# A change to a kernel

A Trainium2 kernel in raw Bass. Each change is traced through the code before it is run; then its result is given, and at the end why.

## The inputs

The reference program's inputs, by name, type and shape:

~~~text
x: float32 [16, 256, 256]
ctx_2048: float32 [16, 256, 512]
mask_BxS2_if0: int32 [16, 256]
mask_BxS2_fk1: float32 [16, 256]
g_xattn: float32 [2]
g_ffn: float32 [2]
L0_xattn_W_in: float32 [256, 256]
L0_xattn_b_in: float32 [256]
L0_xattn_g_res: float32 [256]
L0_xattn_g_init: float32 [512]
L0_ffn_cn_w1: float32 [256, 256]
L0_ffn_cn_b1: float32 [256]
L0_ffn_cn_w2: float32 [256, 128]
L0_ffn_cn_b2: float32 [128]
L0_ffn_cn_w3: float32 [128, 64]
L0_ffn_cn_b3: float32 [64]
L0_ffn_cn_w4: float32 [64, 1]
L0_ffn_cn_b4: float32 [1]
L0_ffn_gc_w1: float32 [256, 128]
L0_ffn_gc_b1: float32 [128]
L0_ffn_gc_w2: float32 [128, 64]
L0_ffn_gc_b2: float32 [64]
L0_ffn_gc_w3: float32 [64, 1]
L0_ffn_gc_b3: float32 [1]
L0_ffn_adaptive_range: float32 [1]
L1_xattn_W_src: float32 [512, 512]
L1_xattn_b_src: float32 [512]
L1_xattn_W_tgt: float32 [256, 256]
L1_xattn_b_tgt: float32 [256]
L1_xattn_W_out: float32 [256, 512]
L1_xattn_b_out: float32 [256]
L1_ffn_U1: float32 [256, 64]
L1_ffn_V1: float32 [64, 1024]
L1_ffn_b1: float32 [1024]
L1_ffn_U2: float32 [1024, 64]
L1_ffn_V2: float32 [64, 256]
L1_ffn_b2: float32 [256]
~~~

## The kernel

This version passes the check below. Parts that the changes do not touch are left out, as marked.

~~~python
import math
from contextlib import ExitStack
import numpy as np
import concourse.bass as bass
from concourse import mybir
F32 = mybir.dt.float32
F32R = mybir.dt.float32r
I32 = mybir.dt.int32
BF16 = mybir.dt.bfloat16
ALU = mybir.AluOpType
ACT = mybir.ActivationFunctionType
AXIS = mybir.AxisListType
P = 128
B, S, D, DC = 16, 256, 256, 512
TILES = B * S // P
TS = S // P
DK = D // P
FK = DC // P
GROUP = 512
GT = GROUP // P
HALF = GROUP // 2
NG = B * S // GROUP
HEADS, HD = 8, 32
QH = 4
# ... lines 25 to 45 left out
SCALE = 1.0 / math.sqrt(HD)
PARTS = 4
# ... lines 48 to 60 stand in the diff
    return 0 <= p < PAIRS and p % PAIR_ROUND < 2
def leaves(p):
# ... lines 63 to 78 left out
def need(eng, sem, count):
    if isinstance(count, int) and count <= 0:
        return
    eng.wait_ge(sem, count)
def need_alone(eng, sem, count, passed):
    if isinstance(count, int):
        return need(eng, sem, count)
    eng.wait_ge(sem, count)
    eng.sem_inc(passed, 1)
# ... lines 88 to 95 left out
def over_batches(eng, body):
    for b in range(HEAD):
        body(b, b % 2)
    with eng.Fori(HEAD // 2, B // 2 - 1) as i:
        body(2 * i, 0)
        body(2 * i + 1, 1)
    for b in range(B - 2, B):
# ... lines 103 to 110 stand in the diff
    return isinstance(b, int) and b == n - 1
def is_at(b, n):
    return isinstance(b, int) and b == n
def is_first(b):
    return isinstance(b, int) and b == 0
def build(nc, x, ctx_in, lens, mask, g_xattn, g_ffn, w_in, b_in, g_res, g_init,
# ... lines 117 to 122 left out
    with ExitStack() as whole:
        def sb(name, shape, dt=F32, stack=whole):
            return stack.enter_context(nc.sbuf_tensor(name, shape, dt))
        def sem(name):
            return whole.enter_context(nc.semaphore(name))
        banks = whole.enter_context(nc.psum_tensor("bank", [P, 8, 512], F32))
        bank = [banks[:, i, :] for i in range(8)]
# ... lines 130 to 132 left out
        ident = sb("ident", [P, P])
# ... lines 134 to 150 left out
        bk_col = sb("bk_col", [P, DK])
        bq_col = sb("bq_col", [P, DK])
# ... lines 153 to 239 left out
        with ExitStack() as st:
            sb("raw_first", [P, 74 * KB // 4], F32, st)
            wsrc_raw = sb("wsrc_raw", [P, FK, DC], F32, st)
            wtgt_raw = sb("wtgt_raw", [P, DK, D], F32, st)
# ... lines 244 to 255 stand in the diff
            c_xnTq = sb("c_xnTq", [P, DK, S], F32, st)
            c_kT = sb("c_kT", [P, DK, S], F32, st)
            c_qT = sb("c_qT", [P, DK, S], F32, st)
# ... lines 259 to 267 stand in the diff
            d_xn = [sb(f"d_xn{s}", [P, GT, D], F32, st) for s in range(2)]
            d_pT = [sb("d_pT0", [P, GROUP], F32R, st)]
            sb("c_last", [P, 72 * KB // 4], F32, st)
# ... lines 271 to 286 left out
        s_passed = sem("waits_passed")
# ... lines 288 to 302 left out
        b_back, b_x2 = sem("b_result_in_psum"), sem("b_x_updated")
# ... lines 304 to 306 left out
        c_xn_ok, c_ctxT_ps, c_ctxT_ok, c_xnT_ps, c_xnTq_ok, c_xnT_ok = (sem("c_" + n) for n in (
            "xn_ready", "ctxT_in_psum", "ctxT_copied", "xnT_in_psum", "xnTq_copied", "xnT_copied"))
        c_k_ps, c_k_ok, c_q_ps, c_q_ok, c_v_ps, c_vraw, c_v_ok = (sem("c_" + n) for n in (
# ... lines 310 to 320 stand in the diff
        s_v1, d_phi = sem("v1_parts_ready"), sem("d_lowrank_high_ready")
        d_xn_ok, d_xT_ps, d_xT_ok, d_p_ps, d_p_ok, d_h_ps, d_h_ok = (sem("d_" + n) for n in (
# ... lines 323 to 326 left out
            "bias_added", "stored"))
        def column(v):
# ... lines 329 to 334 stand in the diff
            (gres_row[:], g_res.rearrange("(c p) -> c p", p=P)),
            (win_raw[:], w_in.rearrange("(c p) e -> p c e", p=P)),
# ... lines 337 to 346 stand in the diff
        ]
        loads_b = [
# ... lines 349 to 367 left out
        weight_turns = ([(wsrc_raw, o, f, wsrcT) for f in range(FK) for o in range(FK)]
                        + [(wtgt_raw, o, f, wtgtT) for f in range(DK) for o in range(DK)]
                        + [(wout_raw, o, f, woutT) for f in range(2 * DK) for o in range(DK)])
        WT_BANKS = len(weight_turns) // 4
        WT_AT = {7: range(0, 2), 8: range(2, 4), 9: range(4, WT_BANKS)}
# ... lines 373 to 382 stand in the diff
            sp.dma_start(lens_i[:], lens).then_inc(s_lens, 16)
            def weights_in(loads, done):
                for dst, src in loads:
                    sp.dma_start(dst, src, allow_slow_non_contiguous=True).then_inc(done, 16)
            def x_in(i, first, last):
                sp.dma_start(x_sb[:, TS * first:TS * last, :].rearrange("p (b k) d -> p b k d", k=TS),
                             x_dram[first:last].rearrange("b p k d -> p b k d")).then_inc(s_x_in[i], 16)
            def stream_a(b):
                need(sp, a_u_ok, b - CTXS + 1)
                need(sp, a_ssqd, b - CTXS + 1)
                sp.dma_start(a_ctx[b % CTXS][:], ctx_dram[b]).then_inc(a_ctx_in[b % CTXS], 16)
# ... lines 394 to 409 left out
            sp.wait_ge(a_out_ps, 10)
            weights_in(loads_c, s_wc)
            weights_in(loads_d, s_wd)
            sp.wait_ge(a_out_ps, B)
# ... lines 414 to 443 stand in the diff
                             .rearrange("p (c k) d -> p c k d", k=TS)).then_inc(d_stored, 16)
            def store_half(n, half):
                sp.wait_ge(d_y_ok, 2 * n + half + 1)
                sp.dma_start(out_dram[n][:, half:half + 1], x_sb[:, GT * n + TS * half:GT * n + TS * (half + 1), :]
# ... lines 448 to 452 left out
            sp.wait_ge(d_stored, 16 * (NG + 1))
        @block.gpsimd
        def _(pool):
            nc.gpsimd.memset(ident[:], 0.0).then_inc(s_zero, 1)
# ... lines 457 to 480 left out
            def next_stats(b, s, tiles, mv, tmp, nstat, npre, nnext, count):
                need_alone(pool, nstat, count, s_passed)
                nc.gpsimd.tensor_scalar(tmp[:], mv[:, :, 1], LN_EPS, None, ALU.add).then_inc(npre, 1)
                nc.gpsimd.tensor_copy(mu[:, bass.ds(tiles * b, tiles)], mv[:, :, 0]).then_inc(nnext, 1)
                need(pool, npre, count)
                nc.gpsimd.tensor_tensor(rstd[:, bass.ds(tiles * b, tiles)], tmp[:],
                                        neg_half[:, 0:tiles], ALU.pow).then_inc(nnext, 1)
            def scales_a(b):
# ... lines 489 to 496 left out
                nc.gpsimd.tensor_scalar(a_tmp[r][:, TS:2 * TS], a_ssq[r][:], 1.0 / DC, RMS_EPS,
                                        ALU.mult, ALU.add).then_inc(a_pre, 1)
# ... lines 499 to 501 left out
                nc.gpsimd.tensor_tensor(a_off[r][:], a_neg[r][:], a_scl[r][:, 0:TS], ALU.mult).then_inc(a_scale, 1)
# ... lines 503 to 510 left out
            def bias_a(b):
                pool.wait_ge(a_xs_ok, b + 1)
                xb = x_sb[:, TS * b:TS * (b + 1), :]
                nc.gpsimd.tensor_tensor(xb, xb, bin_b[:].unsqueeze(1).to_broadcast([P, TS, D]),
                                        ALU.add).then_inc(a_xb, 1)
# ... lines 516 to 545 left out
            def bias_c(b):
                need(pool, c_xn_ok, b + 1)
                xb = x_sb[:, bass.ds(TS * b, TS), :]
                nc.gpsimd.tensor_tensor(xb, xb, bout_b[:].unsqueeze(1).to_broadcast([P, TS, D]),
                                        ALU.add).then_inc(c_xb, 1)
            def split_k(b):
                need_alone(pool, c_k_ok, b + 1, s_passed)
                need_alone(pool, c_stack_in, 16 * STACK_DMAS * b, s_passed)
                nc.gpsimd.tensor_copy(c_parts[:, K_HI, :, :], c_kT[:]).then_inc(c_k_split, 1)
                need(pool, c_k_split, 2 * b + 1)
                nc.gpsimd.tensor_tensor(c_parts[:, K_LO, :, :], c_kT[:], c_parts[:, K_HI, :, :].bitcast(F32),
                                        ALU.subtract).then_inc(c_k_split, 1)
            def split_q(b):
                need(pool, c_qhi_ok, b + 1)
                nc.gpsimd.tensor_tensor(c_parts[:, Q_LO, :, :], c_qT[:], c_parts[:, Q_HI, :, :].bitcast(F32),
# ... lines 561 to 567 stand in the diff
                    split_q(b + 1)
# ... lines 569 to 577 left out
            def split_v1():
                pool.wait_ge(s_wd, 16 * len(loads_d))
                pool.wait_ge(b_x2, NG)
                nc.gpsimd.tensor_copy(v1_hi[:], v1_sb[:]).then_inc(s_v1, 1)
                pool.wait_ge(s_v1, 1)
                nc.gpsimd.tensor_tensor(v1_lo[:], v1_sb[:], v1_hi[:].bitcast(F32), ALU.subtract).then_inc(s_v1, 1)
# ... lines 584 to 589 left out
            pool.wait_ge(c_k_split, 4)
# ... lines 591 to 593 left out
            def bias_d(n, s):
                need(pool, d_xn_ok, n + 1)
                xb = x_sb[:, bass.ds(GT * n, GT), :]
                nc.gpsimd.tensor_tensor(xb, xb, b2_b[:].unsqueeze(1).to_broadcast([P, GT, D]),
                                        ALU.add).then_inc(d_xb, 1)
            over_pairs(pool, NG, bias_d)
        @block.scalar
        def _(act):
            def weights_turned(slot):
                for t in WT_AT.get(slot, ()):
                    raw, _, f, turned = weight_turns[4 * t]
                    act.wait_ge(s_wT_ps, t + 1)
                    rows = 512 // turned.shape[2]
                    nc.scalar.activation(turned[:, f:f + rows, :],
                                         bank[6 + t % 2][:].rearrange("p (f o) -> p f o", f=rows), ACT.Copy,
                                         scale=SCALE if raw is wtgt_raw else 1.0).then_inc(s_wT, 1)
# ... lines 610 to 654 left out
            def layer4_b(p, u):
                act.wait_ge(b_ps[3], 2 * p + u + 1)
                need(act, b_upd, 2 * (p - 1) + u + 1)
                nc.scalar.activation(b_tt[u][:], bank[u][:], ACT.Tanh, bias=cb4[:], scale=0.5).then_inc(b_ok[3], 1)
# ... lines 659 to 695 left out
            nc.scalar.copy(gres_col[:], bank[7][:, 4:4 + DK]).then_inc(s_gate, 1)
            act.wait_ge(s_gate, 2)
            for c in range(DK):
                op = nc.scalar.activation(winT[:, c, :], bank[5][:, c * D:(c + 1) * D], ACT.Copy,
                                          scale=gres_col[:, c:c + 1])
# ... lines 701 to 783 left out
            def high_q(b):
                need(act, c_q_ok, b + 1)
                need(act, c_stack_in, 16 * STACK_DMAS * b)
                nc.scalar.copy(c_parts[:, Q_HI, :, :], c_qT[:]).then_inc(c_qhi_ok, 1)
            def xnTq_c(b, src=5):
                need(act, c_xnT_ps, b + 1)
                need(act, c_q_ps, b)
                need(act, c_xnT_ok, b)
                nc.scalar.copy(c_xnTq[:].rearrange("p c t -> p (c t)"), bank[src][:]).then_inc(c_xnTq_ok, 1)
            def xnT_c(b, s):
# ... lines 794 to 814 stand in the diff
                nc.scalar.copy(c_upT[s][:, hg, :], bank[6][:, hg * S:(hg + 1) * S]).then_inc(c_up_ok, 1)
            def v_c(b, s):
                need(act, c_vraw, b + 1)
                need(act, c_up_ps, 2 * (b - 1))
                for k in range(TS):
                    op = nc.scalar.activation(c_v[s][:, k, :], c_vb[:, k, :], ACT.Copy,
                                              scale=mask_col[:, bass.ds(b, 1), k])
                op.then_inc(c_v_ok, 1)
            def xnT_d(n, c):
                need(act, d_xT_ps, 2 * n + 2 - c)
# ... lines 825 to 840 stand in the diff
                before_last = is_at(b, B - 2)
# ... lines 842 to 866 stand in the diff
                    xnT_d(0, 1)
                    xnT_d(0, 0)
                update_c(b, s, 0)
# ... lines 870 to 878 left out
            high_q(0)
            xnT_c(0, 0)
            slot_b(PAIRS)
            ctxT_c(1, 1, 1)
# ... lines 883 to 890 stand in the diff
                m = 4 * n + j
# ... lines 892 to 908 left out
        def _(pe):
            mm = nc.tensor.matmul
# ... lines 911 to 997 left out
            def layer4_b(p):
                pe.wait_ge(b_ok[2], p + 1)
                need(pe, b_ok[0], 4 * min(p + 1, PAIRS - 1) + 2)
                for u in range(2):
                    rows = slice(u * D // 4, (u + 1) * D // 4)
                    mm(bank[u][:], cw4[rows, :], b_h3[rows, :], start=True, stop=True).then_inc(b_ps[3], 1)
# ... lines 1004 to 1177 left out
            def xnT_c(b, s, dst=5):
                need(pe, c_xn_ok, b + 1)
                need(pe, c_ctxT_ok, 2 * b + 1)
                for c in range(DK):
                    for k in range(TS):
                        op = nc.tensor.transpose(bank[dst][:, c * S + k * P:c * S + (k + 1) * P],
                                                 c_xn[s][:, k, c * P:(c + 1) * P], ident[:])
                op.then_inc(c_xnT_ps, 1)
            def v_c(b, s, k):
                if k == 0:
                    need(pe, c_k_ok, b + 1)
                for f in range(FK):
                    op = mm(bank[4][:, k * D:(k + 1) * D], c_ctxT[s][:, f, k * P:(k + 1) * P],
                            wsrcT[:, f, D:2 * D], start=f == 0, stop=f == FK - 1)
                if k == TS - 1:
                    op.then_inc(c_v_ps, 1)
            def q_c(b, s, dst=5):
                need(pe, c_xnTq_ok, b + 1)
                for m in range(DK):
                    for c in range(DK):
                        op = mm(bank[dst][:, m * S:(m + 1) * S], wtgtT[:, c, m * P:(m + 1) * P],
# ... lines 1199 to 1241 stand in the diff
                        h = QH * hg + j
                        op = mm(bank[6][j * HD:(j + 1) * HD, hg * S:(hg + 1) * S],
                                c_v[s][:, q, h * HD:(h + 1) * HD], c_pT[hg][:, j, q * S:(q + 1) * S],
                                start=q == 0, stop=q == TS - 1)
                op.then_inc(c_up_ps, 1)
# ... lines 1247 to 1250 left out
            def out_begin(b, s):
                need(pe, c_xnT_ok, b + 1)
                need(pe, c_x3, b)
                for f in range(DK):
                    out_part(s, 0, f)
            def out_c(b, s):
# ... lines 1257 to 1260 left out
                op.then_inc(c_out_ps, 1)
            def xnT_d(n, c):
                need(pe, d_xn_ok, n + 1)
                if c == 0:
                    pe.wait_ge(c_vraw, B)
                    need(pe, d_p_ok, n)
                else:
                    pe.wait_ge(c_q_ok, B)
                    need(pe, d_xT_ok, 2 * n - 1)
                    need(pe, d_y_ok, 2 * (n - LEAD - 1))
                for k in range(GT):
                    op = nc.tensor.transpose(bank[4 + c][:, k * P:(k + 1) * P],
                                             d_xn[n % 2][:, k, c * P:(c + 1) * P], ident[:])
                op.then_inc(d_xT_ps, 1)
            def lowrank_d(n):
                if n == 0:
                    pe.wait_ge(s_wd, 16 * len(loads_d))
                need(pe, d_xT_ok, 2 * n + 2)
                for c in range(DK):
                    for half in range(2):
                        op = mm(bank[4][half * RANK:(half + 1) * RANK, 0:HALF], u1_sb[:, c, :],
                                d_xnT[n % 2][:, c, half * HALF:(half + 1) * HALF], start=c == 0, stop=c == DK - 1)
# ... lines 1283 to 1299 stand in the diff
                if last:
# ... lines 1301 to 1331 stand in the diff
                if is_at(b, B - 2):
                    xnT_d(0, 1)
                    xnT_d(0, 0)
                update_c(b, s, 0)
# ... lines 1336 to 1349 left out
            pe.wait_ge(b_x2, NG - 2)
            ctxT_c(1, 1, 1)
            ctxT_c(1, 1, 0)
            back_b(NG - 2)
            k_c(1, 1)
            xnT_c(1, 1)
# ... lines 1356 to 1364 stand in the diff
                for e in range(2):
                    mm(bank[2 * (j % 2) + e][:], v1_hi[:, 2 * j + e, :], d_pT[n % LEAD][:], start=True, stop=False)
                    op = mm(bank[2 * (j % 2) + e][:], v1_lo[:, 2 * j + e, :], d_pT[n % LEAD][:],
# ... lines 1368 to 1378 left out
            def out_d(n, s):
                if n == 0:
                    pe.wait_ge(c_x3, B)
# ... lines 1382 to 1389 left out
            def body_d(n):
# ... lines 1391 to 1400 left out
                if n + LEAD < NG:
                    lowrank_d(n + LEAD)
                if n > 0:
                    out_d(n - 1, 1 - n % 2)
# ... lines 1405 to 1413 stand in the diff
            out_d(NG - 1, 1)
        @block.vector
        def _(dve):
# ... lines 1417 to 1423 left out
            v.tensor_tensor_scan(bound[:], ones_row[:], lens_f[:], -1.0, ALU.mult, ALU.add).then_inc(s_bchain, 1)
            dve.wait_ge(s_bchain, 3)
            v.tensor_scalar(wrap[:], bound[:], 0.0, float(S), ALU.is_lt, ALU.mult).then_inc(s_vconst, 1)
            dve.wait_ge(s_vconst, 2)
            v.tensor_tensor(bound[:], bound[:], wrap[:], ALU.add).then_inc(s_bchain, 1)
# ... lines 1429 to 1492 left out
            def rows(t, count):
# ... lines 1494 to 1502 left out
            def constants_b():
                dve.wait_ge(s_wb, 16 * len(loads_b))
                v.tensor_copy(cw4[:], cw4_col[:].to_broadcast([P, P])).then_inc(s_vconst, 1)
                v.tensor_copy(gw3[:], gw3_col[:].to_broadcast([D // 4, P])).then_inc(s_vconst, 1)
                v.tensor_scalar(cb4[:], cb4[:], 0.5, None, ALU.mult).then_inc(s_vconst, 1)
                v.tensor_scalar(gb3[:], gb3[:], 0.5, None, ALU.mult).then_inc(s_vconst, 1)
                v.tensor_scalar(k_tt[:], arange[:], sgn[:], 0.3, ALU.mult, ALU.mult).then_inc(s_vconst, 1)
                v.tensor_scalar(k_gt[:], arange[:], sgn[:], 0.7, ALU.mult, ALU.mult)
                v.tensor_scalar(k_one[:], sgn[:], 0.1, None, ALU.mult).then_inc(s_vconst, 1)
                dve.wait_ge(s_vconst, 8)
            def constants_c():
                dve.wait_ge(s_wc, 16 * len(loads_c))
                v.tensor_scalar(neg_row[:], neg_row[:], 0.0, MASKED, ALU.is_equal, ALU.mult).then_inc(s_neg, 1)
                v.tensor_scalar(bq_col[:], bq_col[:], SCALE, None, ALU.mult).then_inc(s_scaled, 1)
                v.tensor_scalar(bout_b[:], bout_b[:], gates[:, 2:3], None, ALU.mult).then_inc(s_scaled, 1)
                v.tensor_scalar(b2_b[:], b2_b[:], gates[:, 3:4], None, ALU.mult).then_inc(s_scaled, 1)
                dve.wait_ge(s_scaled, 5)
            def offset_b(p):
# ... lines 1521 to 1525 left out
                v.tensor_scalar(b_kb[:, four], b_gt[:, four], k_gt[:], k_one[:], ALU.mult, ALU.add).then_inc(b_kbok, 1)
                dve.wait_ge(b_kbok, entered_before(p) + 1)
            def update_b(p, u):
# ... lines 1529 to 1539 left out
                v.tensor_tensor(b_o[lane][:, 1, :], b_o[lane][:, 1, :], b_t1[u][:], ALU.subtract).then_inc(b_upd, 1)
            def x_b(n):
# ... lines 1542 to 1545 left out
                op.then_inc(b_x2, 1)
            def stats_b(n):
                g = n % 2
                dve.wait_ge(b_x2, n + 1)
# ... lines 1550 to 1560 left out
            v.tensor_tensor_scan(patch[:], ones_row[:], bank[1][0:B, 0:S], -1.0, ALU.mult, ALU.add).then_inc(s_bchain, 1)
# ... lines 1562 to 1569 left out
            v.tensor_scalar(ginit_b[:], ginit_b[:], math.exp(LOGP), None, ALU.mult).then_inc(s_scaled, 1)
            v.tensor_scalar(bin_b[:], bin_b[:], gates[:, 0:1], None, ALU.mult).then_inc(s_scaled, 1)
# ... lines 1572 to 1644 left out
            def biased(dst, src_bank, col, b, ps, ok, used, use_count):
                need(dve, ps, b + 1)
                need(dve, used, use_count)
                for m in range(DK):
                    op = v.scalar_tensor_tensor(dst[:, m, :], src_bank[:, m * S:(m + 1) * S], col[:, m:m + 1],
                                                mask_b[:, bass.ds(b, 1), :].rearrange("p o t -> p (o t)"),
                                                ALU.add, ALU.mult)
                op.then_inc(ok, 1)
            def v_c(b, src=4):
                need(dve, c_v_ps, b + 1)
# ... lines 1655 to 1683 stand in the diff
                xb = x_sb[:, bass.ds(TS * b, TS), :].rearrange("p k d -> p (k d)")
                v.scalar_tensor_tensor(xb, bank[7][:], gates[:, 2:3], xb, ALU.mult, ALU.add).then_inc(c_x3, 1)
                next_moments(b, s, c_nbn, c_nstat, c_next, c_x3)
# ... lines 1687 to 1694 left out
            def lowrank_d(n):
                need(dve, d_p_ps, n + 1)
                need(dve, d_h_ps, 4 * (n - LEAD + 1))
                parts = [slice(half * RANK, (half + 1) * RANK) for half in range(2)]
                tokens = [slice(half * HALF, (half + 1) * HALF) for half in range(2)]
                pT = d_pT[n % LEAD]
                for half in range(2):
                    op = v.tensor_copy(pT[parts[half], tokens[half]], bank[4][parts[half], 0:HALF])
                op.then_inc(d_phi, 1)
                need(dve, d_phi, n + 1)
                for half in range(2):
                    op = v.tensor_tensor(pT[parts[1 - half], tokens[half]], bank[4][parts[half], 0:HALF],
# ... lines 1707 to 1766 stand in the diff
                    biased(c_kT, bank[4], bk_col, b + 2, c_k_ps, c_k_ok, c_k_split, 2 * (b + 2))
# ... lines 1768 to 1777 left out
            biased(c_qT, bank[7], bq_col, 0, c_q_ps, c_q_ok, c_qlo_ok, 0)
            biased(c_kT, bank[6], bk_col, 0, c_k_ps, c_k_ok, c_k_split, 0)
            slot_b(PAIRS)
# ... lines 1781 to 1789 stand in the diff
                need(dve, d_q_ps, 4 * n + 4)
# ... lines 1791 to 1831 left out
~~~

## The check

Each version is built for the chip and then run in the instruction-level simulator with its race detector on. The run must end, and the outputs must be finite and agree with the reference within bounds. A version can fail by a data race, a semaphore race, a deadlock, NaN or inf, wrong values, a read of memory that it has not written, or a refusal by the build. The simulator fills memory that was never written with NaN and refuses most reads of bytes that still belong to an earlier tile.

## Change 1, to the kernel above

~~~diff
--- before.py
+++ after.py
@@ -48,13 +48,13 @@
 Q_LO, Q_HI, K_HI, K_LO = range(PARTS)
 GCOL = 8
 MASK_ROW = 3 * HD
-STACK_DMAS = 3 * QH + 1
+STACK_DMAS = 7
+SHIFTS = 2
 LEAD = 2
 HEAD = 6
 KB = 1024
 MASKED = -1e30
 OUT_BANK = (7, 5)
-ASIDE = 2 * B - 3
 def group_of(p, u):
     return NG // 2 * (p // PAIR_ROUND) + 2 * (p % 2) + u
 def enters(p):
@@ -103,8 +103,6 @@
         body(b, b % 2)
 def enters_late(b):
     return NG // 2 + b - 1 if isinstance(b, int) and 1 <= b <= NG // 2 else None
-def turned_bank(n, j):
-    return (5, 7)[j % 2] if isinstance(n, int) and n == ASIDE else j
 def beyond(b, n):
     return isinstance(b, int) and b >= n
 def is_last(b, n):
@@ -244,12 +242,20 @@
             wout_raw = sb("wout_raw", [P, DK, 2 * D], F32, st)
         with ExitStack() as st:
             sb("c_first", [P, 4 * KB + KB // 2], F32, st)
-            c_p = [sb(f"c_p{h}", [P, TS, QH, S], F32, st) for h in range(2)]
+            c_junk = sb("c_junk", [P, TS, QH, S], BF16, st)
+            c_nmx = [sb(f"c_nmx{h}", [P, TS, QH], F32, st) for h in range(2)]
+            c_sum = [sb(f"c_sum{h}", [P, TS, QH], F32, st) for h in range(2)]
+            c_ln = [sb(f"c_ln{h}", [P, TS, QH], F32, st) for h in range(2)]
+            c_inv = [sb(f"c_inv{h}", [P, TS, QH], F32, st) for h in range(2)]
+            c_fix = [sb(f"c_fix{h}", [P, TS, QH], F32, st) for h in range(2)]
+            c_shift = [sb(f"c_shift{h}", [P, TS, SHIFTS, QH], F32R, st) for h in range(2)]
+            c_rows = [sb(f"c_rows{h}", [SHIFTS * QH, S], F32R, st) for h in range(2)]
+            sb("c_second", [P, 9 * KB // 4 + 3 * KB // 8 - 16], F32, st)
             c_pT = [sb(f"c_pT{h}", [P, QH, TS * S], F32, st) for h in range(2)]
             c_xnT = [sb(f"c_xnT{s}", [P, DK, S], F32, st) for s in range(2)]
             c_upT = [sb(f"c_upT{s}", [P, DK, S], F32, st) for s in range(2)]
-            c_stack = [None, sb("c_stack1", [MASK_ROW + 1, 2, QH, DK, S], F32R, st)]
-            c_stack[0] = sb("c_stack0", [MASK_ROW + 1, 2, QH, DK, S], F32R, st)
+            c_stack = [None, sb("c_stack1", [MASK_ROW + 1 + SHIFTS, 2, QH, DK, S], F32R, st)]
+            c_stack[0] = sb("c_stack0", [MASK_ROW + 1 + SHIFTS, 2, QH, DK, S], F32R, st)
             c_ctx = [sb(f"c_ctx{s}", [P, TS, DC], F32, st) for s in range(2)]
             c_ctxT = [sb(f"c_ctxT{s}", [P, FK, S], F32, st) for s in range(2)]
             c_xn = [sb(f"c_xn{s}", [P, TS, D], F32, st) for s in range(2)]
@@ -259,9 +265,6 @@
             c_parts = sb("c_parts", [P, PARTS, DK, S], F32R, st)
             c_v = [sb(f"c_v{s}", [P, TS, D], F32, st) for s in range(2)]
             c_vb = sb("c_vb", [P, TS, D], F32, st)
-            c_nmx = [sb(f"c_nmx{h}", [P, TS, QH], F32, st) for h in range(2)]
-            c_sum = [sb(f"c_sum{h}", [P, TS, QH], F32, st) for h in range(2)]
-            c_inv = [sb(f"c_inv{h}", [P, TS, QH], F32, st) for h in range(2)]
         with ExitStack() as st:
             v1_hi = sb("v1_hi", [P, F // P, P], F32R, st)
             v1_lo = sb("v1_lo", [P, F // P, P], F32R, st)
@@ -310,11 +313,13 @@
             "kT_in_psum", "kT_ready", "qT_in_psum", "qT_ready", "v_in_psum", "v_biased", "v_ready"))
         c_k_split, c_qhi_ok, c_qlo_ok, c_stack_in = (sem("c_" + n) for n in (
             "k_parts_ready", "q_high_ready", "q_low_ready", "stacks_in"))
-        c_s_ps, c_mx_ok, c_p_ok, c_inv_ok, c_pn_ok = (sem("c_" + n) for n in (
-            "scores_in_psum", "max_ready", "probs_ready", "inverse_sums_ready", "probs_normalised"))
+        c_s_ps, c_mx_ok, c_sum_ok, c_ln_ok, c_inv_ok = (sem("c_" + n) for n in (
+            "scores_in_psum", "max_ready", "sums_ready", "log_sums_ready", "inverse_sums_ready"))
+        c_fixed, c_shift_hi, c_shift_ok, c_rows_ps, c_rows_ok, c_rows_in = (sem("c_" + n) for n in (
+            "shift_chain", "shift_high_ready", "shift_parts_ready", "shift_rows_in_psum", "shift_rows_ready", "shift_rows_in"))
         s_neg, s_ones = sem("mask_rows_ready"), sem("stack_ones_ready")
-        c_pT_ps, c_pT_act, c_pT_dve, c_up_ps, c_up_ok, c_out_ps, c_xb, c_x3 = (sem("c_" + n) for n in (
-            "probsT_in_psum", "even_probsT_copied", "odd_probsT_copied", "update_in_psum",
+        c_sT_ps, c_pT_ok, c_up_ps, c_up_ok, c_out_ps, c_xb, c_x3 = (sem("c_" + n) for n in (
+            "scoresT_in_psum", "probsT_ready", "update_in_psum",
             "update_copied", "out_in_psum", "bias_added", "x_updated"))
         c_nbn, c_nstat, c_npre, c_next = (sem("c_" + n) for n in (
             "next_bn", "next_moments", "next_chain", "next_stats_ready"))
@@ -329,6 +334,8 @@
             return v.rearrange("(c p) -> p c", p=P)
         def row_on_all(v):
             return v.partition_broadcast(P)
+        def heads_mixed(v):
+            return v.rearrange("(j d) o -> d j o", d=HD)
         loads_a = [
             (gates_row[:, 0:4:2], g_xattn.rearrange("(o c) -> o c", o=1)),
             (gates_row[:, 1:4:2], g_ffn.rearrange("(o c) -> o c", o=1)),
@@ -337,10 +344,14 @@
         ]
         rows_a = [(ginit_b[:], row_on_all(g_init[0:D])), (bin_b[:], row_on_all(b_in))]
         loads_c = [
-            (wsrc_raw[:], w_src.rearrange("(c p) f -> p c f", p=P)),
-            (wtgt_raw[:], w_tgt.rearrange("(c p) f -> p c f", p=P)),
+            *((wsrc_raw[:, c, :], heads_mixed(w_src[c * P:(c + 1) * P])) for c in range(DK)),
+            (wsrc_raw[:, DK:FK, :], w_src[D:2 * D].rearrange("(c p) f -> p c f", p=P)),
+            *((wtgt_raw[:, c, :], heads_mixed(w_tgt[c * P:(c + 1) * P])) for c in range(DK)),
             (wout_raw[:], w_out.rearrange("(c p) f -> p c f", p=P)),
-            (bk_col[:], column(b_src[0:D])), (bq_col[:], column(b_tgt)),
+            *((bk_col[:, c:c + 1], heads_mixed(b_src[c * P:(c + 1) * P].rearrange("(p o) -> p o", o=1)))
+              for c in range(DK)),
+            *((bq_col[:, c:c + 1], heads_mixed(b_tgt[c * P:(c + 1) * P].rearrange("(p o) -> p o", o=1)))
+              for c in range(DK)),
             (mask_b[:], mask.partition_broadcast(P)),
             (mask_col[:], mask.rearrange("b (k p) -> p b k", p=P)), (neg_row[:], mask),
             (bout_b[:], row_on_all(b_out)), (b2_b[:], row_on_all(b2)), (bv_b[:], row_on_all(b_src[D:2 * D])),
@@ -373,10 +384,6 @@
         assert WT_BANKS == 7
         def scores(tc):
             return banks[:, 2 * tc:2 * tc + 2, :].rearrange("p i (j t) -> p (i j) t", t=S)
-        def scores_free(eng, b, hg):
-            n = QH // 2 * (2 * b + hg)
-            need(eng, c_pT_act, n)
-            need(eng, c_pT_dve, n)
         block = whole.enter_context(nc.Block())
         @block.sync
         def _(sp):
@@ -414,30 +421,46 @@
             def stream_c(b, s):
                 need(sp, c_ctxT_ps, 2 * (b - 1))
                 sp.dma_start(c_ctx[s][:], ctx_dram[b]).then_inc(c_ctx_in[s], 16)
-            def stack_c(b, s):
-                if isinstance(b, int) and b == 1:
+            def sides_c(b, s, side, firsts):
+                for c, part in enumerate(firsts):
+                    sp.dma_start(
+                        c_stack[s][c * HD:(c + 1) * HD, side, :, :, :].rearrange("p j g t -> p j (g t)").bitcast(F32),
+                        c_parts[:, part, :, :].rearrange("p g t -> p (g t)").bitcast(F32)).then_inc(c_stack_in, 16)
+            def keys_c(b, s):
+                if b == 1:
                     sp.wait_ge(b_ok[3], 2 * PAIRS)
-                need_alone(sp, c_k_split, 2 * b + 2, s_passed)
-                need_alone(sp, c_qlo_ok, b + 1, s_passed)
-                need_alone(sp, c_s_ps, 2 * TS * (b - 1), s_passed)
-                for c, (first, step) in enumerate(((Q_HI, K_HI - Q_HI), (Q_LO, K_HI - Q_LO), (Q_HI, K_LO - Q_HI))):
-                    for j in range(QH):
-                        sp.dma_start(
-                            c_stack[s][c * HD:(c + 1) * HD, :, j, :, :].rearrange("p a g t -> p a (g t)").bitcast(F32),
-                            c_parts[j * HD:(j + 1) * HD, first:first + step + 1:step, :, :]
-                            .rearrange("p a g t -> p a (g t)").bitcast(F32)).then_inc(c_stack_in, 16)
+                need(sp, c_k_split, 2 * b + 2)
+                need(sp, c_sT_ps, 2 * TS * (b - 1))
+                sides_c(b, s, 1, (K_HI, K_HI, K_LO))
+            def queries_c(b, s):
+                need(sp, c_qlo_ok, b + 1)
+                sides_c(b, s, 0, (Q_HI, Q_LO, Q_HI))
+                if b < 2:
+                    sp.wait_ge(s_ones, b + 1)
                 sp.dma_start(
                     c_stack[s][MASK_ROW:MASK_ROW + 1, 1, :, :, :].rearrange("p j g t -> p (j g) t").bitcast(F32),
                     neg_row[b:b + 1, :].unsqueeze(1).to_broadcast([1, QH * DK, S])).then_inc(c_stack_in, 16)
-            def body_stack(b, s):
-                stack_c(b, s)
-                if not beyond(b + 2, B):
-                    stream_c(b + 2, s)
+            def rows_c(b, s, hg):
+                sp.wait_ge(c_rows_ok, 2 * b + hg + 1)
+                sp.dma_start(c_stack[s][MASK_ROW + 1:MASK_ROW + 1 + SHIFTS, 0, :, hg, :].bitcast(F32),
+                             c_rows[hg][:].bitcast(F32)).then_inc(c_rows_in, 16)
             stream_c(0, 0)
             stream_c(1, 1)
             sp.wait_ge(s_neg, 1)
+            keys_c(0, 0)
+            queries_c(0, 0)
+            stream_c(2, 0)
             for b in range(B):
-                body_stack(b, b % 2)
+                if b > 0:
+                    rows_c(b - 1, 1 - b % 2, 1)
+                if b + 1 < B:
+                    keys_c(b + 1, 1 - b % 2)
+                rows_c(b, b % 2, 0)
+                if b + 1 < B:
+                    queries_c(b + 1, 1 - b % 2)
+                if b + 3 < B:
+                    stream_c(b + 3, 1 - b % 2)
+            rows_c(B - 1, 1, 1)
             def store(n, s):
                 need(sp, d_y_ok, 2 * (n + 1))
                 sp.dma_start(out_dram[n], x_sb[:, bass.ds(GT * n, GT), :]
@@ -561,7 +584,8 @@
                                         ALU.subtract).then_inc(c_qlo_ok, 1)
             def ones_c(s, before, count):
                 pool.wait_ge(before, count)
-                nc.gpsimd.memset(c_stack[s][MASK_ROW:MASK_ROW + 1, 0, :, :, :].bitcast(F32), 1.0).then_inc(s_ones, 1)
+                nc.gpsimd.memset(c_stack[s][MASK_ROW:MASK_ROW + 1 + SHIFTS, :, :, :, :].bitcast(F32), 1.0)\
+                    .then_inc(s_ones, 1)
                 pool.wait_ge(s_ones, s + 1)
             def body_c(b, s):
                 if not is_last(b, B):
@@ -794,21 +818,31 @@
                 need(act, c_xnTq_ok, b + 1)
                 need(act, c_out_ps, b - 1)
                 nc.scalar.copy(c_xnT[s][:], c_xnTq[:]).then_inc(c_xnT_ok, 1)
-            def exps_c(b, hg, tc):
+            def sums_c(b, hg, tc):
                 n = 2 * b + hg
                 need(act, c_mx_ok, TS * n + tc + 1)
-                need(act, c_pT_ps, QH * (n - 1))
+                need(act, c_shift_ok, n - 1)
                 for j in range(QH):
-                    op = nc.scalar.activation(c_p[hg][:, tc, j, :], scores(tc)[:, j, :], ACT.Exp,
+                    op = nc.scalar.activation(c_junk[:, tc, j, :], scores(tc)[:, j, :], ACT.Exp,
                                               bias=c_nmx[hg][:, tc, j:j + 1],
                                               accum_out=c_sum[hg][:, tc, j:j + 1])
-                op.then_inc(c_p_ok, 1)
-            def probsT_c(b, hg, heads=range(0, QH, 2)):
+                op.then_inc(c_sum_ok, 1)
+            def logs_c(b, hg):
                 n = 2 * b + hg
-                for j in heads:
-                    need(act, c_pT_ps, QH * n + j + 1)
-                    need(act, c_up_ps, n - 1)
-                    nc.scalar.copy(c_pT[hg][:, j, :], bank[turned_bank(n, j)][:]).then_inc(c_pT_act, 1)
+                need(act, c_sum_ok, TS * (n + 1))
+                nc.scalar.activation(c_ln[hg][:], c_sum[hg][:], ACT.Ln).then_inc(c_ln_ok, 1)
+                need(act, c_ln_ok, n + 1)
+                nc.scalar.activation(c_inv[hg][:], c_ln[hg][:], ACT.Exp, scale=-1.0).then_inc(c_inv_ok, 1)
+            def rows_c(b, hg):
+                n = 2 * b + hg
+                need(act, c_rows_ps, n + 1)
+                need(act, c_rows_in, 16 * (n - 1))
+                nc.scalar.copy(c_rows[hg][:], bank[6][0:SHIFTS * QH, hg * S:(hg + 1) * S]).then_inc(c_rows_ok, 1)
+            def probsT_c(b, hg, q):
+                n = 2 * b + hg
+                need(act, c_sT_ps, TS * n + q + 1)
+                need(act, c_up_ps, n - 1)
+                nc.scalar.activation(c_pT[hg][:, :, q * S:(q + 1) * S], scores(q), ACT.Exp).then_inc(c_pT_ok, 1)
             def update_c(b, s, hg):
                 need(act, c_up_ps, 2 * b + hg + 1)
                 need(act, c_out_ps, b - 1)
@@ -825,16 +859,22 @@
                 need(act, d_p_ps, n - 1)
                 nc.scalar.copy(d_xnT[n % 2][:, c, :], bank[4 + c][:]).then_inc(d_xT_ok, 1)
             def last_c(b, s):
-                probsT_c(b - 1, 1, (0,))
-                exps_c(b, 0, 0)
-                probsT_c(b - 1, 1, (2,))
-                exps_c(b, 0, 1)
+                rows_c(b - 1, 1)
+                sums_c(b, 0, 0)
+                sums_c(b, 0, 1)
+                logs_c(b, 0)
+                probsT_c(b - 1, 1, 0)
+                probsT_c(b - 1, 1, 1)
+                xnT_d(1, 1)
                 update_c(b - 1, 1 - s, 1)
-                xnT_d(1, 1)
-                exps_c(b, 1, 0)
-                exps_c(b, 1, 1)
+                rows_c(b, 0)
+                sums_c(b, 1, 0)
+                sums_c(b, 1, 1)
+                logs_c(b, 1)
+                probsT_c(b, 0, 0)
+                probsT_c(b, 0, 1)
                 xnT_d(1, 0)
-                probsT_c(b, 0)
+                rows_c(b, 1)
                 update_c(b, s, 0)
             def body_c(b, s):
                 last, first, ahead = is_last(b, B), is_first(b), not beyond(b + 2, B)
@@ -842,25 +882,30 @@
                 if last:
                     last_c(b, s)
                     return
-                exps_c(b, 0, 0)
-                exps_c(b, 0, 1)
                 if not first:
-                    probsT_c(b - 1, 1)
-                if not last:
-                    high_q(b + 1)
+                    rows_c(b - 1, 1)
+                sums_c(b, 0, 0)
+                sums_c(b, 0, 1)
+                logs_c(b, 0)
+                if not first:
+                    probsT_c(b - 1, 1, 0)
+                high_q(b + 1)
+                if not first:
+                    probsT_c(b - 1, 1, 1)
                 if ahead:
                     ctxT_c(b + 2, s, 1)
                 if not first:
                     update_c(b - 1, 1 - s, 1)
-                if not last:
-                    v_c(b + 1, 1 - s)
+                v_c(b + 1, 1 - s)
                 if ahead:
                     ctxT_c(b + 2, s, 0)
-                exps_c(b, 1, 0)
-                exps_c(b, 1, 1)
-                if not last:
-                    xnT_c(b + 1, 1 - s)
-                probsT_c(b, 0)
+                rows_c(b, 0)
+                sums_c(b, 1, 0)
+                sums_c(b, 1, 1)
+                logs_c(b, 1)
+                probsT_c(b, 0, 0)
+                probsT_c(b, 0, 1)
+                xnT_c(b + 1, 1 - s)
                 if ahead:
                     xnTq_c(b + 2)
                 if before_last:
@@ -883,8 +928,10 @@
             ctxT_c(1, 1, 0)
             v_c(0, 0)
             xnTq_c(1)
+            nc.scalar.preload_act_table_set("natural_log_exp_and_others")
             over_batches(act, body_c)
-            probsT_c(B - 1, 1)
+            probsT_c(B - 1, 1, 0)
+            probsT_c(B - 1, 1, 1)
             update_c(B - 1, 1, 1)
             act.wait_ge(s_wd, 16 * len(loads_d))
             def hidden_d(n, j):
@@ -1199,43 +1246,48 @@
                                 c_xnTq[:, c, :], start=c == 0, stop=c == DK - 1)
                 op.then_inc(c_q_ps, 1)
             def scores_c(b, s, hg):
+                n = 2 * b + hg
                 need(pe, c_stack_in, 16 * STACK_DMAS * (b + 1))
                 if isinstance(b, int) and b < 2:
                     pe.wait_ge(s_ones, b + 1)
-                scores_free(pe, b, hg - 1)
-                need(pe, c_p_ok, TS * (2 * b + hg))
                 for tc in range(TS):
+                    need(pe, c_pT_ok, TS * (n - 2) + tc + 1)
+                    if isinstance(n, int) and n == 1:
+                        pe.wait_ge(c_sum_ok, tc + 1)
                     for j in range(QH):
-                        op = mm(scores(tc)[:, j, :], c_stack[s][:, 0, j, hg, tc * P:(tc + 1) * P],
-                                c_stack[s][:, 1, j, hg, :], start=True, stop=True)
+                        op = mm(scores(tc)[:, j, :], c_stack[s][0:MASK_ROW + 1, 0, j, hg, tc * P:(tc + 1) * P],
+                                c_stack[s][0:MASK_ROW + 1, 1, j, hg, :], start=True, stop=True)
                     op.then_inc(c_s_ps, 1)
-            def probsT_c(b, hg, heads=range(QH)):
+            def rows_c(b, hg):
                 n = 2 * b + hg
-                for j in heads:
-                    if j % 2 == 0:
-                        need(pe, c_pn_ok, 2 * n + j // 2 + 1)
-                        later = TS * (n + 1) + j // 2 + 1
-                        if not (isinstance(n, int) and n == ASIDE):
-                            need(pe, c_p_ok, min(later, TS * 2 * B) if isinstance(n, int) else later)
-                    if isinstance(n, int) and n == ASIDE:
-                        if j == 0:
-                            pe.wait_ge(c_q_ok, B)
-                            pe.wait_ge(d_xT_ok, 1)
-                        elif j == 1:
-                            pe.wait_ge(c_x3, b)
-                        else:
-                            pe.wait_ge((c_pT_act, c_pT_dve)[j % 2], QH // 2 * n + 1)
-                    for q in range(TS):
-                        for tc in range(TS):
-                            op = nc.tensor.transpose(
-                                bank[turned_bank(n, j)][:, q * S + tc * P:q * S + (tc + 1) * P],
-                                c_p[hg][:, tc, j, q * P:(q + 1) * P], ident[:])
-                    op.then_inc(c_pT_ps, 1)
+                need(pe, c_shift_ok, n + 1)
+                if isinstance(n, int) and n < 2:
+                    pe.wait_ge(b_x2, NG)
+                need(pe, c_up_ok, n - 1 if is_last(b, B) and hg == 1 else n)
+                for tc in range(TS):
+                    op = nc.tensor.transpose(
+                        bank[6][0:SHIFTS * QH, hg * S + tc * P:hg * S + (tc + 1) * P],
+                        c_shift[hg][:, tc, :, :].rearrange("p a j -> p (a j)").bitcast(F32), ident[:])
+                op.then_inc(c_rows_ps, 1)
+            def scoresT_c(b, s, hg, q):
+                n = 2 * b + hg
+                need(pe, c_rows_in, 16 * (n + 1))
+                if is_last(b, B) and hg == 1:
+                    need(pe, c_pT_ok, TS * n + q + 1 - TS)
+                else:
+                    need(pe, c_sum_ok, TS * (n + 1) + q + 1)
+                rows = slice(0, MASK_ROW + 1 + SHIFTS)
+                for j in range(QH):
+                    op = mm(scores(q)[:, j, :], c_stack[s][rows, 1, j, hg, q * P:(q + 1) * P],
+                            c_stack[s][rows, 0, j, hg, :], start=True, stop=True)
+                op.then_inc(c_sT_ps, 1)
             def update_c(b, s, hg):
                 if is_first(b) and hg == 0:
                     pe.wait_ge(b_x2, NG)
-                scores_free(pe, b, hg + 1)
+                need(pe, c_pT_ok, TS * (2 * b + hg + 1))
                 need(pe, c_v_ok, b + 1)
+                if is_last(b, B) and hg == 0:
+                    pe.wait_ge(c_rows_ok, 2 * B)
                 need(pe, c_up_ok, 2 * b + hg)
                 for q in range(TS):
                     for j in range(QH):
@@ -1283,17 +1335,21 @@
                 op.then_inc(d_p_ps, 1)
             def last_c(b, s):
                 scores_c(b, s, 0)
-                probsT_c(b - 1, 1, range(0, 2))
+                rows_c(b - 1, 1)
                 lowrank_d(0)
-                probsT_c(b - 1, 1, range(2, QH))
+                xnT_d(1, 1)
+                out_begin(b - 1, 1 - s)
+                scoresT_c(b - 1, 1 - s, 1, 0)
+                scoresT_c(b - 1, 1 - s, 1, 1)
+                scores_c(b, s, 1)
                 update_c(b - 1, 1 - s, 1)
-                xnT_d(1, 1)
-                scores_c(b, s, 1)
-                out_begin(b - 1, 1 - s)
                 xnT_d(1, 0)
+                rows_c(b, 0)
                 out_c(b - 1, 1 - s)
-                probsT_c(b, 0)
+                scoresT_c(b, s, 0, 0)
                 lowrank_d(1)
+                scoresT_c(b, s, 0, 1)
+                rows_c(b, 1)
                 update_c(b, s, 0)
             def body_c(b, s):
                 last, first, ahead = is_last(b, B), is_first(b), not beyond(b + 2, B)
@@ -1301,31 +1357,32 @@
                     last_c(b, s)
                     return
                 scores_c(b, s, 0)
-                if not last:
-                    q_c(b + 1, 1 - s)
-                    v_c(b + 1, 1 - s, 0)
+                if not first:
+                    rows_c(b - 1, 1)
+                q_c(b + 1, 1 - s)
+                v_c(b + 1, 1 - s, 0)
                 if first:
                     back_b(NG - 1)
                 if not first:
-                    probsT_c(b - 1, 1, range(0, 2))
+                    scoresT_c(b - 1, 1 - s, 1, 0)
                 if ahead:
                     ctxT_c(b + 2, s, 1)
                 if not first:
-                    probsT_c(b - 1, 1, range(2, QH))
-                if not first:
+                    scoresT_c(b - 1, 1 - s, 1, 1)
                     out_begin(b - 1, 1 - s)
-                if not last:
-                    v_c(b + 1, 1 - s, 1)
+                v_c(b + 1, 1 - s, 1)
                 if not first:
                     update_c(b - 1, 1 - s, 1)
                 scores_c(b, s, 1)
                 if ahead:
                     ctxT_c(b + 2, s, 0)
+                rows_c(b, 0)
                 if not first:
                     out_c(b - 1, 1 - s)
                 if ahead:
                     k_c(b + 2, s, 4, range(0, 1))
-                probsT_c(b, 0)
+                scoresT_c(b, s, 0, 0)
+                scoresT_c(b, s, 0, 1)
                 if ahead:
                     k_c(b + 2, s, 4, range(1, DK))
                     xnT_c(b + 2, s)
@@ -1356,9 +1413,9 @@
             pe.wait_ge(c_vraw, 1)
             pe.wait_ge(b_ok[3], 2 * PAIRS)
             over_batches(pe, body_c)
-            probsT_c(B - 1, 1)
             out_begin(B - 1, 1)
-            update_c(B - 1, 1, 1)
+            scoresT_c(B - 1, 1, 1, 0)
+            scoresT_c(B - 1, 1, 1, 1)
             def hidden_d(n, j):
                 need(pe, d_p_ok, n + 1)
                 need(pe, d_h_ok, 4 * n + j - 1)
@@ -1405,9 +1462,11 @@
                 second_d(n, 2)
                 second_d(n, 3)
             pe.wait_ge(s_v1, 2)
-            scores_free(pe, B, 0)
+            pe.wait_ge(c_pT_ok, TS * (2 * B - 1) + 1)
             hidden_d(0, 0)
+            pe.wait_ge(c_pT_ok, TS * 2 * B)
             hidden_d(0, 1)
+            update_c(B - 1, 1, 1)
             out_c(B - 1, 1)
             for n in range(NG):
                 body_d(n)
@@ -1655,29 +1714,28 @@
                 need(dve, c_v_ok, b)
                 v.tensor_tensor(c_vb[:], bank[src][:].rearrange("p (k d) -> p k d", k=TS),
                                 bv_b[:].unsqueeze(1).to_broadcast([P, TS, D]), ALU.add).then_inc(c_vraw, 1)
-            def maxima_c(b, s, hg, tiles=range(TS)):
+            def maxima_c(b, s, hg):
                 n = 2 * b + hg
-                need(dve, c_p_ok, TS * (n - 1))
-                for tc in tiles:
+                need(dve, c_sum_ok, TS * (n - 1))
+                for tc in range(TS):
                     need_alone(dve, c_s_ps, TS * n + tc + 1, s_passed)
                     v.tensor_reduce(c_nmx[hg][:, tc, :], scores(tc), AXIS.X, ALU.max, negate=True)\
                         .then_inc(c_mx_ok, 1)
-            def inverse_c(b, hg):
-                need(dve, c_p_ok, TS * (2 * b + hg) + TS)
-                v.reciprocal(c_inv[hg][:], c_sum[hg][:]).then_inc(c_inv_ok, 1)
-            def normalise_c(b, hg, half):
+            def shift_c(b, hg):
                 n = 2 * b + hg
-                if half == 0:
-                    need(dve, c_inv_ok, n + 1)
-                js = slice(2 * half, 2 * half + 2)
-                pr = c_p[hg][:, :, js, :]
-                v.tensor_tensor(pr, pr, c_inv[hg][:, :, js].unsqueeze(3).to_broadcast([P, TS, 2, S]), ALU.mult)\
-                    .then_inc(c_pn_ok, 1)
-            def probsT_c(b, hg, j):
-                n = 2 * b + hg
-                need(dve, c_pT_ps, QH * n + j + 1)
-                need(dve, c_up_ps, n - 1)
-                v.tensor_copy(c_pT[hg][:, j, :], bank[turned_bank(n, j)][:]).then_inc(c_pT_dve, 1)
+                need(dve, c_inv_ok, n + 1)
+                v.tensor_tensor(c_fix[hg][:], c_inv[hg][:], c_sum[hg][:], ALU.mult).then_inc(c_fixed, 1)
+                need(dve, c_fixed, 3 * n + 1)
+                v.scalar_tensor_tensor(c_fix[hg][:], c_fix[hg][:], -1.0, c_ln[hg][:], ALU.add, ALU.add)\
+                    .then_inc(c_fixed, 1)
+                need(dve, c_fixed, 3 * n + 2)
+                v.tensor_tensor(c_fix[hg][:], c_nmx[hg][:], c_fix[hg][:], ALU.subtract).then_inc(c_fixed, 1)
+                need(dve, c_rows_ps, n - 1)
+                need(dve, c_fixed, 3 * n + 3)
+                v.tensor_copy(c_shift[hg][:, :, 0, :], c_fix[hg][:]).then_inc(c_shift_hi, 1)
+                need(dve, c_shift_hi, n + 1)
+                v.tensor_tensor(c_shift[hg][:, :, 1, :], c_fix[hg][:], c_shift[hg][:, :, 0, :].bitcast(F32),
+                                ALU.subtract).then_inc(c_shift_ok, 1)
             def finish_c(b, s):
                 need(dve, c_out_ps, b + 1)
                 need(dve, c_xb, b + 1)
@@ -1707,60 +1765,36 @@
                                          pT[parts[half], tokens[half]].bitcast(F32), ALU.subtract)
                 op.then_inc(d_p_ok, 1)
             def last_c(b, s):
-                maxima_c(b, s, 0, (0,))
-                probsT_c(b - 1, 1, 1)
-                maxima_c(b, s, 0, (1,))
-                probsT_c(b - 1, 1, 3)
+                maxima_c(b, s, 0)
                 lowrank_d(0)
+                shift_c(b, 0)
                 maxima_c(b, s, 1)
-                inverse_c(b, 0)
-                normalise_c(b, 0, 0)
-                normalise_c(b, 0, 1)
-                inverse_c(b, 1)
-                normalise_c(b, 1, 0)
-                probsT_c(b, 0, 1)
-                probsT_c(b, 0, 3)
-                normalise_c(b, 1, 1)
                 finish_c(b - 1, 1 - s)
+                shift_c(b, 1)
+                lowrank_d(1)
             def body_c(b, s):
                 last, first = is_last(b, B), is_first(b)
                 if last:
                     last_c(b, s)
                     return
                 maxima_c(b, s, 0)
-                if not last:
-                    biased(c_qT, bank[5], bq_col, b + 1, c_q_ps, c_q_ok, c_qlo_ok, b + 1)
+                biased(c_qT, bank[5], bq_col, b + 1, c_q_ps, c_q_ok, c_qlo_ok, b + 1)
                 if first:
                     x_b(NG - 1)
                 if not first and not beyond(b + 2, B):
                     xn_c(b + 2, s)
                 if is_at(b, B - 2):
                     xn_d(0)
-                if not first:
-                    probsT_c(b - 1, 1, 1)
-                inverse_c(b, 0)
-                normalise_c(b, 0, 0)
-                if first:
-                    v_c(b + 1)
-                    maxima_c(b, s, 1)
-                if not first:
-                    probsT_c(b - 1, 1, 3)
-                normalise_c(b, 0, 1)
-                if not first and not last:
-                    v_c(b + 1)
-                if not first:
-                    maxima_c(b, s, 1)
+                shift_c(b, 0)
+                v_c(b + 1)
+                maxima_c(b, s, 1)
                 if enters_late(b) is not None:
                     stats_b(enters_late(b))
                 if first:
                     xn_c(b + 2, s)
                 if not first:
                     finish_c(b - 1, 1 - s)
-                probsT_c(b, 0, 1)
-                inverse_c(b, 1)
-                normalise_c(b, 1, 0)
-                probsT_c(b, 0, 3)
-                normalise_c(b, 1, 1)
+                shift_c(b, 1)
                 if is_at(b, B - 2):
                     xn_d(1)
                 if not beyond(b + 2, B):
@@ -1781,9 +1815,6 @@
             x_b(NG - 2)
             biased(c_kT, bank[4], bk_col, 1, c_k_ps, c_k_ok, c_k_split, 2)
             over_batches(dve, body_c)
-            probsT_c(B - 1, 1, 1)
-            probsT_c(B - 1, 1, 3)
-            lowrank_d(1)
             xn_d(2)
             finish_c(B - 1, 1)
             def second_d(n, s):
~~~

### Trace

1. Hunks in order.
   - Constants: `STACK_DMAS` 13→7, `SHIFTS = 2`; `ASIDE` and `turned_bank` go.
   - SBUF: `c_p` is replaced by `c_junk`, small statistics, `c_shift`, `c_rows` and the filler `c_second`; `c_stack` gains two partitions.
   - Semaphores: `c_sum_ok`, `c_ln_ok`, the shift and rows group, `c_sT_ps` and `c_pT_ok` replace `c_p_ok`, `c_pn_ok` and the `c_pT_*` set.
   - Loads: weight and bias rows are mixed by head.
   - SP: `stack_c` becomes `keys_c`, `queries_c`, `rows_c`.
   - Pool: the ones memset covers three partitions and both sides.
   - ACT: sums, logs, rows copy and exp of transposed scores; new orders in `last_c` and `body_c`; a table preload.
   - PE: `scores_c`, `rows_c`, `scoresT_c`, `update_c` and their orders; the tail moves `update_c(B - 1, 1, 1)`.
   - DVE: `shift_c` replaces normalising; `lowrank_d(1)` moves into `last_c`.

2. Does `STACK_DMAS = 7` match? `keys_c` issues 3, `queries_c` issues 3 + 1. `scores_c(b)` waits for 112(b+1). Can `keys_c(b+1)` add to the count early? It needs `c_k_split` at 2(b+1)+2, and `split_k(b+1)` first waits for `c_stack_in` at 112(b+1), so all seven of batch b have landed. The count closes.

3. Does the head mixing agree with the stack? `(j d) o -> d j o` puts row 32j+d on partition 4d+j. The DMA reads 128 partitions in order and fills 32 partitions × 4 j, so partition 4d+j lands at row d, head j. The source partition stays in dim 0. The biases use the same map, and V rows stay plain. Consistent.

4. Layout: `c_first` is 4608 floats, 18 KiB. The old `c_p` pair took 16384 B. The new group is 4096 + 320 + 128 + 2048 + 10688 = 17280 B, so later buffers move up 896 B. `c_stack0` used to end at 90 KiB, where the overlay reserved by `c_last` also ended (18 + 72); it now ends 896 B above. What sits at 90 KiB in the later overlay is in left-out lines, so this stays an open risk, not a finding. The net end grows 704 B.

5. Mask and ones rows: the memset covers partitions 96–98 on both sides, then the mask DMA rewrites row 96 of side 1 after `sp.wait_ge(s_ones, b + 1)`. Side 1 rows 97, 98 hold ones; side 0 rows 97, 98 receive the shift rows before `scoresT_c`, which waits for `c_rows_in` at 16(n+1). Every operand row has a writer.

6. Score banks 0–3: first trips n=0, 1. `scores_c(0, s, 1)` waits for `c_sum_ok` tc+1. `scoresT_c` for n=0 waits for `c_sum_ok` 2+q+1, so the sums of n=1 have left that bank pair. n=2 waits for `c_pT_ok` tc+1. A middle trip n=12 waits for 21, 22, the exps of n=10. The rotation is ordered.

7. Bank 6: `rows_c(n)` waits for `c_up_ok` n, so earlier ACT reads have ended. `update_c(n)` follows `scoresT_c(n)`, which follows `c_rows_in`, hence `c_rows_ok`. In the last batch rows n=31 waits for 30, and `update_c` for n=30 waits for `c_rows_ok` 32. No unordered access there.

8. Normal body, possible cycle? ACT runs `rows_c(b,0)`, two sums, logs, `probsT_c(b,0,0)`, `probsT_c(b,0,1)`. PE has issued `scores_c(b,1)`, `rows_c(b,0)`, and then both `scoresT_c`. DVE gives `shift_c(b,0)` before `maxima_c(b,s,1)`. Each wait is met by something ahead of it.

9. `last_c` with b=15, first half. PE: scores n=30, rows n=29 (`c_shift_ok` 30 from batch 14), `lowrank_d(0)` (`d_xT_ok` 2, given by ACT in batch 14), `xnT_d(1,1)`, `out_begin`, scoresT n=29, scores n=31, update n=29. ACT mirrors with rows, sums n=30, logs, `probsT_c` n=29, `xnT_d(1,1)` making `d_xT_ok` 3, update. DVE `lowrank_d(0)` gives `d_p_ok` 1, which PE needs for `xnT_d(1,0)`. This half advances.

10. `last_c`, second half. PE order: `rows_c(b, 0)`, `out_c`, `scoresT_c(b, s, 0, 0)`, `lowrank_d(1)`, `scoresT_c(b, s, 0, 1)`. ACT order: `probsT_c(b, 0, 0)`, `probsT_c(b, 0, 1)`, `xnT_d(1, 0)`. Does `lowrank_d(1)` need anything behind the second exp? Its line is `need(pe, d_xT_ok, 2 * n + 2)`, which is 4. The ACT copies raise it by one each: (0,1) gives 1, (0,0) gives 2, (1,1) gives 3, (1,0) gives 4. So PE stands until ACT performs `xnT_d(1, 0)`.

11. What does ACT wait for before that? `probsT_c(15, 0, 1)` has n=30, q=1 and `need(act, c_sT_ps, TS * n + q + 1)`, which is 62. `scoresT_c` raises `c_sT_ps` once per call: 60 after n=29, 61 after `scoresT_c(b, s, 0, 0)`. The 62nd comes from `scoresT_c(b, s, 0, 1)`, which PE issues only after `lowrank_d(1)`. The Trainium skill states ACT's queue is strict FIFO, and that PE's reordering only pulls weight loads ahead while matmuls stay in program order. Neither side can pass its wait.

12. Can another line break the circle? The removed order had ACT do `xnT_d(1, 0)` before `probsT_c(b, 0)`, and PE's transposes all before `lowrank_d(1)`. In the new order nothing else printed increments `d_xT_ok` or `c_sT_ps`. The counts here, 4 and 62, are above 0, so `need` emits the waits. The circle is closed on every schedule.

13. Weighing: stacks, banks and shift chain hold as printed. The 896 B move is only a possible race through unseen lines. The PE/ACT cycle at batch 15, `d_xT_ok` 4 against `c_sT_ps` 62, is certain whenever the run reaches it. The forecast is a hang.

Verdict before the run: it deadlocks (chance of passing: 3 in 100).

### Result

The version read memory that it had not written, or went out of bounds.

~~~text
RuntimeError: Attempt to read data for sbuf tensor c_stack0 (id: 186) accessed memory that's potentially conflicting with
  - d_xnT0 (line 123, 
~~~

## Trying a fix

Step 4 names it: `c_stack0` ends 896 B above 90 KiB, where the cut message's `d_xnT0` likely starts. ACT writes that before `scoresT_c` re-reads stack 0. `c_second` must shrink 896 B, 2672 to 2448 floats. The patch also opens step 11's separate cycle.

~~~diff
--- before.py
+++ after.py
@@ -251,5 +251,5 @@
             c_shift = [sb(f"c_shift{h}", [P, TS, SHIFTS, QH], F32R, st) for h in range(2)]
             c_rows = [sb(f"c_rows{h}", [SHIFTS * QH, S], F32R, st) for h in range(2)]
-            sb("c_second", [P, 9 * KB // 4 + 3 * KB // 8 - 16], F32, st)
+            sb("c_second", [P, 10 * KB // 4 - 112], F32, st)
             c_pT = [sb(f"c_pT{h}", [P, QH, TS * S], F32, st) for h in range(2)]
             c_xnT = [sb(f"c_xnT{s}", [P, DK, S], F32, st) for s in range(2)]
@@ -873,6 +873,6 @@
                 logs_c(b, 1)
                 probsT_c(b, 0, 0)
+                xnT_d(1, 0)
                 probsT_c(b, 0, 1)
-                xnT_d(1, 0)
                 rows_c(b, 1)
                 update_c(b, s, 0)
~~~

The new group becomes 4096 + 320 + 128 + 2048 + 9792 = 16384 B, so `c_stack0` ends at 90 KiB again, and the small buffers stay inside the old `c_p0`. ACT now raises `d_xT_ok` to 4 before it waits for `c_sT_ps` 62, which lets `lowrank_d(1)` and the second `scoresT_c` proceed. Allocator padding of the 32 B tensors, and a race of the earlier `lowrank_d(1)` with an unseen overlay, remain possible. Passing is likelier than not. Chance of passing: 77 in 100.

The patched version passed the check.

The run confirms the two edits together: the shorter `c_second` brings `c_stack0` back to its old end, and `xnT_d(1, 0)` between the two exps opens the circle of steps 10 to 12. Neither hunk was run alone, and the patched version was not run on a chip. Both cure their faults; the second only moves a copy. No part of the change is given up. That `d_xnT0` starts at 90 KiB rests on left-out lines.

## Why change 1 failed

The rule is in the code: two overlays share bytes, and the spacers `c_first` and `c_last` keep apart the tensors that live at the same time. The later overlay holds `v1_hi`, `v1_lo`, `d_xn`, `d_pT0` (18432 B in all, with eight blocks in each `v1` tensor) and `c_last` (73728 B), so its next byte is 92160. Before the change `c_stack0` ended exactly there.

The overhang is the last 224 floats of side 1, head 3, `hg` 1. The likely pair is `xnT_d(0, 0)` on ACT in batch 14 and the key read of `scoresT_c(b - 1, 1 - s, 1, 0)` on PE in `last_c`.

The second rule is that an in-order engine must not wait for something that stands, on another engine, behind its own later work. ACT's old order had `xnT_d(1, 0)` ahead of `probsT_c(b, 0)`, which kept it.

A chip would be harmed: the overlap is physical, and transposed activations would replace keys still to be read.

The trace in hindsight. Step 4 went wrong. It found that `c_stack0` "now ends 896 B above" the 90 KiB mark, then set this aside as "an open risk", and step 13 called it "only a possible race". Step 13's claim that the stacks hold falls with it, and so does its forecast of a hang as what the run would report. Step 9's waits are met as it lists them, but its "This half advances" covers waits only: the refused n=29 read most likely stands in that half.

`sb("c_last", [P, 72 * KB // 4], F32, st)` is a spacer, and the old end met it to the byte. The code also shows `d_*` data being written while an even-batch stack is live: `xnT_d(0, 1)` and `xnT_d(0, 0)` in batch 14, against `scoresT_c` of n=29 in `last_c`. Step 9 passed these in that order without asking about addresses.

The circle of steps 10 to 12 recounts correctly. It lies later than the n=29 reads, so the address fault comes first. The hang itself was not run.

To carry over. When a change resizes buffers in a hand-laid overlay with spacers, add up in bytes the end of every buffer still live when the other overlay is first written. Where such a buffer runs past the spacer, find the tensor that starts there: if that tensor is written on the shared bytes after the buffer last wrote them and before the buffer reads them, the overrun is a fault. Then place it in time against the other faults found.
